# A change to a kernel

A Trainium2 kernel in raw Bass. Each change is traced through the code before it is run; then its result is given, and at the end why.

## The inputs

The reference program's inputs, by name, type and shape:

~~~text
x: float32 [8, 256, 512]
ctx_512: float32 [8, 256, 128]
L0_attn_w_in: float32 [2048, 512]
L0_attn_w_out: float32 [512, 1024]
L0_attn_conv_w: float32 [1024, 1, 4]
L0_attn_conv_b: float32 [1024]
L0_attn_D: float32 [1024]
L0_xattn_Wq: float32 [512, 512]
L0_xattn_Wkv_expand: float32 [1024, 128]
L0_xattn_Wout: float32 [512, 512]
L0_ffn_W_router: float32 [512, 8]
L0_ffn_We_gate: float32 [8, 512, 352]
L0_ffn_We_up: float32 [8, 512, 352]
L0_ffn_We_down: float32 [8, 352, 512]
L0_ffn_Ws_gate: float32 [512, 704]
L0_ffn_Ws_up: float32 [512, 704]
L0_ffn_Ws_down: float32 [704, 512]
~~~

## The kernel

This version passes the check below. Parts that the changes do not touch are left out, as marked.

~~~python
from contextlib import ExitStack
import concourse.bass as bass
from concourse import mybir
F32 = mybir.dt.float32
F32R = mybir.dt.float32r
BF16 = mybir.dt.bfloat16
I32 = mybir.dt.int32
U32 = mybir.dt.uint32
ALU = mybir.AluOpType
ACT = mybir.ActivationFunctionType
AX_X = mybir.AxisListType.X
P = 128
B, S, D = 8, 256, 512
# ... lines 14 to 17 left out
TILES = GT // P
DC = D // P
DI = 1024
JC = DI // P
TAPS = 4
EPS = 1e-5
def three_pass(pe, out, a_hi, a_lo, b_hi, b_lo, first, last):
    pe.matmul(out, a_hi, b_lo, start=first, stop=False)
    pe.matmul(out, a_lo, b_hi, start=False, stop=False)
    return pe.matmul(out, a_hi, b_hi, start=False, stop=last)
# ... lines 28 to 33 left out
        self.sq = sb(name + "_ln_sq", [P, n])
        self.mean = sb(name + "_ln_mean", [P, n])
        self.sq_eps = sb(name + "_ln_sq_eps", [P, n])
        self.diff_sq = sb(name + "_ln_diff_sq", [P, n])
        self.var = sb(name + "_ln_var", [P, n])
        self.power = sb(name + "_ln_power", [P, n])
        self.rstd = sb(name + "_ln_rstd", [P, n])
def moments(dve, x, ln, step, base, var_done):
    for k in range(ln.n + 3):
        moments_step(dve, x, ln, k, step, base, var_done)
def moments_step(dve, x, ln, k, step, base, var_done):
    n, s = ln.n, ln.stats
    if 0 <= k < n:
        dve.bn_stats(s[:, k], x[:, k]).then_inc(step, 1)
    if k == n:
        dve.wait_ge(step, base + n)
        dve.tensor_tensor(ln.sum[:], s[:, :, 1], s[:, :, 4], ALU.add).then_inc(step, 1)
        dve.tensor_tensor(ln.diff[:], s[:, :, 1], s[:, :, 4], ALU.subtract).then_inc(step, 1)
        dve.tensor_tensor(ln.sq[:], s[:, :, 2], s[:, :, 5], ALU.add).then_inc(step, 1)
    if k == n + 1:
        dve.wait_ge(step, base + n + 3)
        dve.tensor_scalar(ln.mean[:], ln.sum[:], 0.5, None, ALU.mult).then_inc(step, 1)
        dve.tensor_scalar(ln.sq_eps[:], ln.sq[:], 1.0 / D, EPS, ALU.mult, ALU.add).then_inc(step, 1)
        dve.scalar_tensor_tensor(ln.diff_sq[:], ln.diff[:], 0.25, ln.diff[:], ALU.mult, ALU.mult).then_inc(step, 1)
    if k == n + 2:
        dve.wait_ge(step, base + n + 6)
        dve.tensor_tensor(ln.var[:], ln.sq_eps[:], ln.diff_sq[:], ALU.add).then_inc(var_done, 1)
def gated_conv(nc, x_t, x_tok, w_in, w_out, conv_w, conv_b, gain, x1_dram, arena, following, x1, ln, ident,
               xt_next, ctx_t, ctx_next):
    with ExitStack() as ctx:
        def sb(name, shape, dt=F32):
            return ctx.enter_context(nc.sbuf_tensor(name, shape, dt))
        def sem(name):
            return ctx.enter_context(nc.semaphore(name))
        w_raw = sb("a_w_raw", [P, 2, 1024])
        half = JC * DC * 2 * P
# ... lines 70 to 74 left out
        bias = sb("a_bias", [P, JC])
# ... lines 76 to 85 left out
        ps_proj = ctx.enter_context(nc.psum_tensor("a_ps_proj", [P, 2, 2, GT], F32))
        ps_out = ctx.enter_context(nc.psum_tensor("a_ps_out", [P, TILES, D], F32))
# ... lines 88 to 108 left out
        ln_step = sem("a_ln_step")
        ln_const = sem("a_ln_const")
        var_done = sem("a_var_done")
        rstd_done = sem("a_rstd_done")
# ... lines 113 to 184 left out
        def _(act):
# ... lines 186 to 207 left out
            def group(g):
                for j in range(JC):
                    xcj = xc[:, j % 2].rearrange("p b s -> p (b s)")
                    act.wait_ge(proj_done, JC * g + j + 1)
                    act.activation(xcj, ps_proj[:, j % 2, 0], ACT.Identity,
                                   scale=taps[:, j, TAPS - 1:TAPS], bias=bias[:, j:j + 1]).then_inc(tap_last, 1)
# ... lines 214 to 231 left out
        def _(dve):
            dve.sem_inc(conv_done, BANKS)
            for c in range(DC):
                dve.wait_ge(x_hi_done, c + 1)
                dve.tensor_tensor(x_lo[:, c], x_raw[:, c], x_hi[:, c].bitcast(F32), ALU.subtract).then_inc(first_lo_done, 1)
            dve.wait_ge(consts_loaded, 48)
            def h_rest(g, j):
                dve.wait_ge(h_hi_done, JC * g + j + 1)
                dve.tensor_tensor(h_lo[:, j], hf[:, j % 2], h_hi[:, j].bitcast(F32), ALU.subtract).then_inc(h_lo_done, 1)
            def conv(g):
                for j in range(JC):
# ... lines 243 to 254 left out
                    dve.scalar_tensor_tensor(hf[:, j % 2], xc[:, j % 2].rearrange("p b s -> p (b s)"),
                                             dgain[:, j:j + 1], sg[:, j % 2], ALU.mult, ALU.mult).then_inc(h_done, 1)
# ... lines 257 to 262 left out
            with dve.Fori(0, GROUPS - 1) as g:
# ... lines 264 to 267 left out
                dve.wait_ge(rstd_done, g + 1)
                dve.wait_ge(x1_stored, 16 * g)
                for t in range(TILES):
                    dve.tensor_scalar(x1[:, t], xt[:, t], ln.mean[:, t:t + 1], ln.rstd[:, t:t + 1],
                                      ALU.subtract, ALU.mult).then_inc(x1_ready, 1)
# ... lines 273 to 276 left out
        def _(pe):
            pe.wait_ge(first_lo_done, DC)
            with pe.Fori(0, GROUPS) as g:
                pe.wait_ge(x_lo_done, g)
                for j in range(JC):
                    pe.wait_ge(w_lo_done, j + 1)
                    for side, free in ((0, conv_done), (1, gate_free)):
                        pe.wait_ge(free, JC * g + j + 1)
                        for c in range(DC):
                            mm = three_pass(pe, ps_proj[:, j % 2, side], wi_hi[:, j, c, side], wi_lo[:, j, c, side],
                                            x_hi[:, c], x_lo[:, c], c == 0, c == DC - 1)
                    mm.then_inc(proj_done, 1)
                pe.wait_ge(w_lo_done, W_UNITS)
                pe.wait_ge(out_free, TILES * g)
                for j in range(JC):
                    pe.wait_ge(h_lo_done, JC * g + j + 1)
                    for t in range(TILES):
                        mm = three_pass(pe, ps_out[:, t], h_hi[:, j, t * P:(t + 1) * P], h_lo[:, j, t * P:(t + 1) * P],
                                        wo_hi[:, j], wo_lo[:, j], j == 0, j == JC - 1)
                        if j == JC - 1:
                            mm.then_inc(out_done, 1)
HEADS = 16
HD = D // HEADS
HC = P // HD
# ... lines 301 to 303 left out
class CrossWeights:
    def __init__(self, arena, w_q, w_kv, w_o):
        n = DC * D
        h = n // 2
        at = [arena[:, k:k + size] for k, size in ((0, n), (n, n), (2 * n, n), (3 * n, n), (4 * n, h), (4 * n + h, h))]
# ... lines 309 to 313 left out
def cross_attention(nc, x1_dram, ctx_t, weights, x2_dram, left_ln, ident, xt, c_raw, res, ln, spare, split_dram):
    with ExitStack() as ctx:
        def sb(name, shape, dt=F32):
            return ctx.enter_context(nc.sbuf_tensor("b_" + name, shape, dt))
        def sem(name):
            return ctx.enter_context(nc.semaphore("b_" + name))
        def pair(name):
            return [sem(name + "_even"), sem(name + "_odd")]
        wq_hi, wq_lo, wkv_hi, wkv_lo = weights.q_hi, weights.q_lo, weights.kv_hi, weights.kv_lo
        wo_hi, wo_lo = weights.o_hi, weights.o_lo
        UH = HEADS // 2
        UC = DC // 2
        BT = S // P
        K_ROWS = 3 * HD
        M_ROWS = K_ROWS + 2
# ... lines 329 to 335 stand in the diff
        c_lo = sb("c_lo", [P, 2, S], F32R)
        split = spare[:, 0:16 * S].rearrange("p (u s c t) -> p u s c t", u=2, s=4, c=UC)
        a_hi = spare[:, 16 * S:20 * S].rearrange("p (c t) -> p c t", c=DC)
        a_lo = spare[:, 20 * S:24 * S].rearrange("p (c t) -> p c t", c=DC)
        sk = sb("sk", [P, 2, 2, UH, S], F32R)
        sq = sb("sq", [P, 2, 2, UH, S], F32R)
# ... lines 342 to 352 stand in the diff
        ps_x = ctx.enter_context(nc.psum_tensor("b_ps_x", [P, 2, 512], F32))
        ps_o = ctx.enter_context(nc.psum_tensor("b_ps_o", [P, 2, 512], F32))
        consts = sem("consts")
        inputs_loaded = pair("inputs_loaded")
        res_loaded = pair("res_loaded")
        c_hi_done = sem("c_hi_done")
        c_lo_done = sem("c_lo_done")
# ... lines 360 to 366 stand in the diff
        s_ready = sem("s_ready")
        max_done = sem("max_done")
# ... lines 369 to 380 stand in the diff
        out_ready = sem("out_ready")
        out_added = sem("out_added")
        ln_step = sem("ln_step")
        var_done = sem("var_done")
        rstd_done = sem("rstd_done")
        normed_done = sem("normed_done")
# ... lines 387 to 392 stand in the diff
            return tile[:, BT * (b % GB):BT * (b % GB) + BT]
        def rows_of(dram, b):
            return dram[b // GB][:, BT * (b % GB):BT * (b % GB) + BT]
        def x_count(b, u):
            return 6 * b + u + 1
        def k_count(b, u):
# ... lines 399 to 404 stand in the diff
        @block.sync
        def _(sp):
            def store_k(b, u):
                sp.wait_ge(xkq_lo_done, k_count(b, u))
# ... lines 409 to 421 stand in the diff
                    for r, s in enumerate(parts):
                        sp.dma_start(into[r * HD:(r + 1) * HD, b % 2, u].rearrange("p (c h) t -> p c h t", c=UC).bitcast(F32),
                                     split_dram[u, s].rearrange("(h r) (c t) -> r c h t", h=HC, c=UC).bitcast(F32))\
                            .then_inc(stack_loaded[u], 16)
# ... lines 426 to 432 stand in the diff
                    sp.wait_ge(normed_stored, 16)
                sp.dma_start(half(xt, b), rows_of(x1_dram, b)).then_inc(inputs_loaded[b % 2], 16)
                sp.wait_ge(c_lo_done, b - 1)
                sp.dma_start(c_raw[:, (b % 2) * S:(b % 2 + 1) * S],
                             ctx_t[b // GB][:, (b % 2) * S:(b % 2 + 1) * S]).then_inc(inputs_loaded[b % 2], 16)
            def load_res(b):
                sp.dma_start(half(res, b), rows_of(x1_dram, b)).then_inc(res_loaded[b % 2], 16)
            for t in range(FIRST_T, END_T):
                if 0 <= t - 2 < NORMED:
                    sp.wait_ge(normed_done, TILES + BT * (t - 2) + BT)
                    sp.dma_start(rows_of(x2_dram, t - 2), half(res, t - 2)).then_inc(normed_stored, 16)
                if real(t):
                    load_peaks(t, 1)
                if 2 <= t + 4 < B:
# ... lines 447 to 449 left out
                if t == -1:
                    sp.wait_ge(normed_done, TILES)
                    sp.dma_start(x1_dram[LAST], res[:]).then_inc(normed_stored, 16)
# ... lines 453 to 468 left out
            sp.wait_ge(xkq_ready, x_count(B - 1, 1))
# ... lines 470 to 473 left out
        def _(pool):
            def context(b):
                pool.wait_ge(c_hi_done, b + 1)
                pool.tensor_tensor(c_lo[:, b % 2], c_raw[:, (b % 2) * S:(b % 2 + 1) * S], c_hi[:, b % 2].bitcast(F32),
                                   ALU.subtract).then_inc(c_lo_done, 1)
            def cut(b, u, i):
                h = UH * u + i
                pool.wait_ge(exp_done, order(b, u, i) + 1)
# ... lines 482 to 516 stand in the diff
            def context(b):
                if b >= 2:
                    act.wait_ge(inputs_loaded[b % 2], 32 * (b // 2))
                    act.wait_ge(v_ready, 2 * (b - 2) + 2)
                act.activation(c_hi[:, b % 2], c_raw[:, (b % 2) * S:(b % 2 + 1) * S], ACT.Copy).then_inc(c_hi_done, 1)
            def turned(b, u):
                act.wait_ge(xkq_ready, x_count(b, u))
                if b:
                    act.wait_ge(xkq_ready, q_count(b - 1, 1))
                act.activation(x_hi[:, UC * u:UC * u + UC].rearrange("p c t -> p (c t)"), ps_pj[:, u], ACT.Copy)\
                    .then_inc(xkq_hi_done, 1)
# ... lines 528 to 534 stand in the diff
                act.activation(split[:, u, QH].rearrange("p c t -> p (c t)"), ps_pj[:, 1], ACT.Copy).then_inc(xkq_hi_done, 1)
# ... lines 536 to 562 stand in the diff
                            queries(b, 0)
                else:
                    if real(b):
                        if i == 0:
                            keys(b, 1)
                        if i == 4:
                            queries(b, 1)
                    if real(t + 1):
                        if i == 5:
# ... lines 572 to 598 stand in the diff
                dve.wait_ge(xkq_hi_done, x_count(b, u))
                cs = slice(UC * u, UC * u + UC)
                dve.tensor_tensor(x_lo[:, cs].rearrange("p c t -> p (c t)"), ps_pj[:, u],
                                  x_hi[:, cs].rearrange("p c t -> p (c t)").bitcast(F32), ALU.subtract).then_inc(xkq_lo_done, 1)
            def keys(b, u):
                dve.wait_ge(xkq_hi_done, k_count(b, u))
                dve.tensor_tensor(split[:, u, KL].rearrange("p c t -> p (c t)"), ps_pj[:, u],
                                  split[:, u, KH].rearrange("p c t -> p (c t)").bitcast(F32), ALU.subtract)\
                    .then_inc(xkq_lo_done, 1)
            def queries(b, u):
                dve.wait_ge(xkq_hi_done, q_count(b, u))
                dve.tensor_tensor(split[:, u, QL].rearrange("p c t -> p (c t)"), ps_pj[:, 1],
                                  split[:, u, QH].rearrange("p c t -> p (c t)").bitcast(F32), ALU.subtract)\
# ... lines 612 to 616 left out
            def maxima(b, u, i):
# ... lines 618 to 621 left out
                for k, cols in ((0, slice(0, P)), (1, slice(P, 3 * P))):
# ... lines 623 to 625 left out
            def add(b, k):
                if k == 0:
                    dve.wait_ge(res_loaded[b % 2], 16 * (b // 2 + 1))
                dve.wait_ge(out_ready, 2 * b + k + 1)
                r = half(res, b)[:, k]
                dve.tensor_tensor(r, ps_pj[:, 0], r, ALU.add).then_inc(out_added, 1)
            def norm_step(b, k):
# ... lines 633 to 651 stand in the diff
                    if i < BT and 0 <= t - 2 < NORMED:
                        normed(t - 2, i)
                    if real(b):
# ... lines 655 to 660 left out
                    if i == 7 and real(o):
                        add(o, 0)
                else:
                    if real(b):
# ... lines 665 to 668 left out
                    if real(o):
                        if i == 2:
                            norm_step(o, 0)
                        if i == 3:
# ... lines 673 to 694 stand in the diff
                    peaks(0, 0)
            for t in range(0, B):
                for u in range(2):
                    for i in range(UH):
# ... lines 699 to 710 stand in the diff
        def _(pe):
            def turn(b, u):
                if u == 0:
# ... lines 714 to 723 left out
                for c in range(UC):
                    for k in range(BT):
                        mm = pe.transpose(ps_pj[:, u, c * S + k * P:c * S + (k + 1) * P],
                                          half(xt, b)[:, k, (UC * u + c) * P:(UC * u + c + 1) * P], ident[:])
                mm.then_inc(xkq_ready, 1)
            def keys(b, u):
# ... lines 730 to 734 left out
                for c in range(UC):
                    cols = slice((UC * u + c) * P, (UC * u + c + 1) * P)
                    mm = three_pass(pe, ps_pj[:, u, c * S:(c + 1) * S], wkv_hi[:, 0, cols], wkv_lo[:, 0, cols],
                                    c_hi[:, b % 2], c_lo[:, b % 2], True, True)
                mm.then_inc(xkq_ready, 1)
            def query(b, c):
# ... lines 741 to 745 left out
                for j in range(DC):
                    mm = three_pass(pe, ps_pj[:, 1, c % UC * S:(c % UC + 1) * S], wq_hi[:, j, cols], wq_lo[:, j, cols],
                                    x_hi[:, j], x_lo[:, j], j == 0, j == DC - 1)
                if c % UC == UC - 1:
                    mm.then_inc(xkq_ready, 1)
            def value(b, k):
# ... lines 752 to 757 left out
                else:
                    if real(t + 2):
                        pe.wait_ge(xkq_lo_done, q_count(t + 2, 1))
                    else:
                        pe.wait_ge(v_done, 2 * t + 2)
                rows = slice(k * P, (k + 1) * P)
                three_pass(pe, ps_pj[:, k], c_hi[:, b % 2, rows], c_lo[:, b % 2, rows], wkv_hi[:, 1], wkv_lo[:, 1],
# ... lines 765 to 781 stand in the diff
                    mm = three_pass(pe, ps_pj[:, 0], a_hi[:, c, rows], a_lo[:, c, rows], wo_hi[:, c], wo_lo[:, c],
                                    c == 0, c == DC - 1)
                if part == 1:
                    mm.then_inc(out_ready, 1)
            def scores(b, u, i):
# ... lines 787 to 791 left out
                q, k = (s[0:K_ROWS, b % 2, u, i] for s in (sq, sk))
                for r in range(BT):
                    mm = pe.matmul(ps_s[:, n % 2, r * P:(1 + 2 * r) * P], q[:, r * P:(r + 1) * P], k[:, 0:(r + 1) * P],
                                   start=True, stop=True)
                mm.then_inc(s_ready, 1)
            def peaks(b, u):
# ... lines 798 to 812 stand in the diff
                for r in range(BT):
                    mm = pe.matmul(ps_x[:, i % 2, 2 * r * P:(2 + r) * P], k[:, r * P:(r + 1) * P], q[:, r * P:S],
                                   start=True, stop=True)
# ... lines 816 to 837 stand in the diff
                    if real(b):
                        if i == 0:
                            turn(b, 0)
# ... lines 841 to 845 left out
                    if real(o) and i in (5, 6):
                        out(o, 0, i - 5)
                else:
                    if real(b):
# ... lines 850 to 857 left out
            for u in range(2):
                for i in range(UH):
                    fill(-2, u, i)
            for i in range(UH):
                fill(-1, 0, i)
            for i in range(UH):
                scores(0, 0, i)
                fill(-1, 1, i)
            for i in range(UH):
# ... lines 867 to 869 left out
            for t in range(0, B):
                for u in range(2):
                    for i in range(UH):
# ... lines 873 to 884 stand in the diff
E_N = 8
DE = 352
DS = 704
# ... lines 888 to 890 left out
S_ROWS = [slice(0, P)] * (S_UNITS - 1) + [slice(P - HALF, P)]
SLOTS = 256
# ... lines 893 to 895 left out
NT = T // P
# ... lines 897 to 904 left out
class Shared:
# ... lines 906 to 939 left out
        self.ps_x = psum("s_ps_x", [P, 2, GT], F32)
# ... lines 941 to 947 left out
    def turn(self, pe, xt, ident, n, c):
        pe.wait_ge(self.x_lo_done, DC * n + c + 1)
        for t in range(TILES):
            mm = pe.transpose(self.ps_x[:, c % 2, t * P:(t + 1) * P], xt[:, t, c * P:(c + 1) * P], ident[:])
        mm.then_inc(self.x_ready, 1)
    def x_round(self, act, n, c):
        act.wait_ge(self.x_ready, DC * n + c + 1)
        act.activation(self.x_hi[:, c], self.ps_x[:, c % 2], ACT.Copy).then_inc(self.x_hi_done, 1)
# ... lines 956 to 959 left out
    def hidden(self, pe, n, u, x_done=None):
        pe.wait_ge(self.h_done, self.U * n + max(0, u - 1))
        for s, column in ((0, u * P), (1, DS + HALF + u * P)):
            if s == 1 and u == self.U - 1:
                break
            at = slice(column, column + P)
            for c in range(DC):
                if x_done is not None and s == 0:
                    pe.wait_ge(self.x_lo_done, self.BANKS + DC * x_done + c + 1)
                mm = three_pass(pe, self.ps_h[:, u % 2, s], self.gu_hi[:, c, at], self.gu_lo[:, c, at],
                                self.x_hi[:, c], self.x_lo[:, c], c == 0, c == DC - 1)
        mm.then_inc(self.h_ready, 1)
    def gate(self, act, n, u):
# ... lines 973 to 979 left out
        act.activation(self.h_hi[rows, u], self.hf[rows, u % 2], ACT.Copy).then_inc(self.h_hi_done, 1)
    def up(self, dve, n, u):
# ... lines 982 to 984 left out
        dve.tensor_tensor(self.hf[rows, u % 2], self.ps_h[rows, u % 2, 0 if u == self.U - 1 else 1], self.sg[rows, u % 2],
                          ALU.mult).then_inc(self.h_done, 1)
# ... lines 987 to 989 left out
    def down(self, pe, n, t):
        pe.wait_ge(self.out_free, TILES * n + t + 1)
        for u, rows in enumerate(S_ROWS):
            pe.wait_ge(self.h_lo_done, self.U * n + u + 1)
            mm = three_pass(pe, self.ps_out[:, t % 2], self.h_hi[rows, u, t * P:(t + 1) * P],
# ... lines 995 to 1000 left out
def route(nc, x2_dram, w_router, sums, ln, ident, shared, w_gate_up, w_down, we_gate_up, we_down, raw, xg, x2_rows,
          kept, x_next, rt):
    with ExitStack() as ctx:
        def sb(name, shape, dt=F32):
            return ctx.enter_context(nc.sbuf_tensor("r_" + name, shape, dt))
        def sem(name):
            return ctx.enter_context(nc.semaphore("r_" + name))
        xt = (x_next, sb("xt", [P, TILES, D]))
        before = sb("before", [P, P])
        ones = sb("ones", [P, P])
# ... lines 1011 to 1020 left out
        keep = sb("keep", [P, E_N, NT])
# ... lines 1022 to 1028 left out
        pick = sb("pick", [P, 2, NT, E_N])
# ... lines 1030 to 1035 left out
        base = sb("base", [P, E_N])
# ... lines 1037 to 1052 left out
        consts = sem("consts")
# ... lines 1054 to 1061 left out
        ln_step = sem("ln_step")
        var_done = sem("var_done")
        rstd_done = sem("rstd_done")
# ... lines 1065 to 1083 left out
        LAST = GROUPS - 1
# ... lines 1085 to 1330 left out
def experts(nc, x2_rows, w_gate_up, w_down, y_dram, ident, raw, xg, x2_first, x2_next, y, y_stored, rt):
    with ExitStack() as ctx:
        def sb(name, shape, dt=F32):
            return ctx.enter_context(nc.sbuf_tensor("e_" + name, shape, dt))
        def sem(name):
            return ctx.enter_context(nc.semaphore("e_" + name))
        U = len(E_UNITS)
        HALVES = 2
# ... lines 1339 to 1352 left out
        ps_h = ctx.enter_context(nc.psum_tensor("e_ps_h", [P, U, 2, SLOTS], F32))
        ps_x = ctx.enter_context(nc.psum_tensor("e_ps_x", [P, HALVES, HC2, SLOTS], F32))
# ... lines 1355 to 1573 left out
        def sb(name, shape, dt=F32):
            return ctx.enter_context(nc.sbuf_tensor("c_" + name, shape, dt))
        def sem(name):
            return ctx.enter_context(nc.semaphore("c_" + name))
        res = sb("res", [P, TILES, D])
# ... lines 1579 to 1595 left out
        ln_step = sem("ln_step")
        var_done = sem("var_done")
        rstd_done = sem("rstd_done")
        out_ready = sem("out_ready")
# ... lines 1600 to 1696 left out
            def normalize(g):
                dve.wait_ge(rstd_done, g + 1)
                for t in range(TILES):
                    dve.tensor_scalar(res[:, t], res[:, t], ln.mean[:, t:t + 1], ln.rstd[:, t:t + 1],
                                      ALU.subtract, ALU.mult).then_inc(out_ready, 1)
# ... lines 1702 to 1771 left out
    split = nc.dram_tensor("qk_split", (2, 4, P, 2 * S), F32R, kind="Internal").ap()
# ... lines 1773 to 1776 left out
        def sb(name, shape, dt=F32):
            return ctx.enter_context(nc.sbuf_tensor("f_" + name, shape, dt))
# ... lines 1779 to 1849 left out
~~~

## The check

Each version is built for the chip and then run in the instruction-level simulator with its race detector on. The run must end, and the outputs must be finite and agree with the reference within bounds. A version can fail by a data race, a semaphore race, a deadlock, NaN or inf, wrong values, a read of memory that it has not written, or a refusal by the build. The simulator fills memory that was never written with NaN and refuses most reads of bytes that still belong to an earlier tile.

## Change 1, to the kernel above

~~~diff
--- before.py
+++ after.py
@@ -329,7 +329,8 @@
         LAST = GROUPS - 1
         KH, KL, QH, QL = range(4)
         mask = sb("mask", [P, 3 * P])
-        ones = sb("ones", [P, HD])
+        pick = sb("pick", [P, HC, HD])
+        spread = sb("spread", [P, HC, P], F32R)
         x_hi = sb("x_hi", [P, DC, S], F32R)
         x_lo = sb("x_lo", [P, DC, S], F32R)
         c_hi = sb("c_hi", [P, 2, S], F32R)
@@ -342,11 +343,14 @@
         v = sb("v", [P, 2, BT, D])
         dump = sb("dump", [P, 2, 3 * P])
         peak = sb("peak", [P, 2, BT, UH])
-        m_hi = sb("m_hi", [UH, 2, S], F32R)
-        m_lo = sb("m_lo", [UH, 2, S], F32R)
+        m_split = sb("m_split", [HD + UH, 2, S], F32R)
+        m_hi, m_lo = m_split[0:UH], m_split[HD:HD + UH]
         pt = sb("pt", [P, HEADS, 3 * P])
-        rinv = sb("rinv", [P, 2, S])
+        rinv = sb("rinv", [P, S])
+        r_hi = sb("r_hi", [P, S], F32R)
+        r_lo = sb("r_lo", [P, S], F32R)
         a_raw = sb("a_raw", [P, DC, S])
+        left_bias = sb("left_bias", [P, TILES])
         bln = Moments(sb, "x2", BT)
         ps_pj = ctx.enter_context(nc.psum_tensor("b_ps_pj", [P, 2, 512], F32))
         ps_s = ctx.enter_context(nc.psum_tensor("b_ps_s", [P, 2, 512], F32))
@@ -360,7 +364,7 @@
         xkq_ready = sem("xkq_ready")
         xkq_hi_done = sem("xkq_hi_done")
         xkq_lo_done = sem("xkq_lo_done")
-        split_stored = pair("split_stored")
+        split_stored = sem("split_stored")
         stack_loaded = pair("stack_loaded")
         v_ready = sem("v_ready")
         v_done = sem("v_done")
@@ -369,12 +373,14 @@
         m_ready = sem("m_ready")
         m_hi_done = sem("m_hi_done")
         m_lo_done = sem("m_lo_done")
-        m_loaded = pair("m_loaded")
+        m_loaded = sem("m_loaded")
         e_ready = sem("e_ready")
         exp_done = sem("exp_done")
         cut_done = sem("cut_done")
-        o_ready = sem("o_ready")
-        rinv_done = sem("rinv_done")
+        sums_o_ready = sem("sums_o_ready")
+        rinv_lo_done = sem("rinv_lo_done")
+        r_hi_o_kept = sem("r_hi_o_kept")
+        spread_ready = sem("spread_ready")
         a_raw_done = sem("a_raw_done")
         a_hi_done = sem("a_hi_done")
         a_lo_done = sem("a_lo_done")
@@ -387,6 +393,7 @@
         normed_stored = sem("normed_stored")
         FIRST_T, END_T = -2, B + 1
         NORMED = B - GB
+        spread_from = a_raw[:, 0:2].rearrange("p a t -> p (a t)").rearrange("p (c h m) -> p c h m", c=HC, h=HC)
         def real(b):
             return 0 <= b < B
         def half(tile, b):
@@ -399,6 +406,18 @@
             return 6 * b + 3 + 2 * u
         def q_count(b, u):
             return 6 * b + 4 + 2 * u
+        def sums_count(b):
+            return 3 * b + 1
+        def o_count(b, u):
+            return 3 * b + 2 + u
+        def inverse_count(b):
+            return 2 * b + 1
+        def inverse_lo_count(b):
+            return 2 * b + 2
+        def r_hi_count(b):
+            return 1 + 3 * b + 1
+        def o_kept_count(b, u):
+            return 1 + 3 * b + 2 + u
         def order(b, u, i):
             return HEADS * b + UH * u + i
         block = ctx.enter_context(nc.Block())
@@ -409,13 +428,13 @@
                 if b:
                     sp.wait_ge(stack_loaded[u], 96 * b)
                 sp.dma_start(split_dram[u, KH:KL + 1].rearrange("s p n -> p s n").bitcast(F32),
-                             split[:, u, KH:KL + 1].rearrange("p s c t -> p s (c t)").bitcast(F32)).then_inc(split_stored[u], 16)
+                             split[:, u, KH:KL + 1].rearrange("p s c t -> p s (c t)").bitcast(F32)).then_inc(split_stored, 16)
             def store_q(b, u):
                 sp.wait_ge(xkq_lo_done, q_count(b, u))
                 sp.dma_start(split_dram[u, QH:QL + 1].rearrange("s p n -> p s n").bitcast(F32),
-                             split[:, u, QH:QL + 1].rearrange("p s c t -> p s (c t)").bitcast(F32)).then_inc(split_stored[u], 16)
+                             split[:, u, QH:QL + 1].rearrange("p s c t -> p s (c t)").bitcast(F32)).then_inc(split_stored, 16)
             def load_stack(b, u):
-                sp.wait_ge(split_stored[u], 32 * (b + 1))
+                sp.wait_ge(split_stored, 32 * (2 * b + u + 1))
                 if b >= 2:
                     sp.wait_ge(e_ready, order(b - 2, u, UH - 1) + 1)
                 for into, parts in ((sk, (KH, KL, KH)), (sq, (QL, QH, QH))):
@@ -426,7 +445,7 @@
             def load_peaks(b, u):
                 sp.wait_ge(m_lo_done, 2 * b + u + 1)
                 for r, m in ((K_ROWS, m_hi), (K_ROWS + 1, m_lo)):
-                    sp.dma_start(sq[r:r + 1, b % 2, u].bitcast(F32), m[:, u].bitcast(F32)).then_inc(m_loaded[u], 16)
+                    sp.dma_start(sq[r:r + 1, b % 2, u].bitcast(F32), m[:, u].bitcast(F32)).then_inc(m_loaded, 16)
             def load_inputs(b):
                 sp.wait_ge(xkq_ready, x_count(b - 2, 1))
                 if b // GB == LAST:
@@ -482,35 +501,44 @@
                 diagonal = pt[:, h].rearrange("p (k n) -> p k n", n=P)[:, 0:3:2]
                 pool.affine_select(out=diagonal, in_=diagonal, compare_op=ALU.is_ge, fill=0.0, base=0,
                                    pattern=[[0, 2], [1, P]], channel_multiplier=-1).then_inc(cut_done, 1)
-            def rest(b, c):
-                pool.wait_ge(a_hi_done, DC * b + c + 1)
-                pool.tensor_tensor(a_lo[:, c], a_raw[:, c], a_hi[:, c].bitcast(F32), ALU.subtract).then_inc(a_lo_done, 1)
+            def rest(b, u):
+                pool.wait_ge(a_hi_done, 2 * b + u + 1)
+                cs = slice(UC * u, UC * u + UC)
+                pool.tensor_tensor(a_lo[:, cs], a_raw[:, cs], a_hi[:, cs].bitcast(F32), ALU.subtract).then_inc(a_lo_done, 1)
             context(0)
             pool.memset(mask[:], 0.0).then_inc(consts, 1)
             pool.memset(ln.power[:], -0.5).then_inc(consts, 1)
             pool.memset(bln.power[:], -0.5).then_inc(consts, 1)
-            pool.memset(ones[:], 1.0).then_inc(consts, 1)
-            pool.wait_ge(consts, 4)
+            pool.memset(pick[:], 0.0).then_inc(consts, 1)
+            pool.memset(a_raw[:, 0:2], 0.0).then_inc(consts, 1)
+            pool.wait_ge(consts, 5)
             for c in (0, 2):
                 pool.affine_select(out=mask[:, c * P:(c + 1) * P], in_=mask[:, c * P:(c + 1) * P], compare_op=ALU.is_ge,
                                    fill=MASKED, base=0, pattern=[[-1, P]], channel_multiplier=1).then_inc(consts, 1)
-            pool.wait_ge(var_done, 1)
-            pool.tensor_tensor(left_ln.rstd[:], left_ln.var[:], left_ln.power[:], ALU.pow).then_inc(rstd_done, 1)
+            for c in range(HC):
+                pool.memset(pick[:, c, c:HD:HC], 1.0).then_inc(consts, 1)
+            pool.affine_select(out=spread_from, in_=spread_from, compare_op=ALU.not_equal, fill=1.0, base=0,
+                               pattern=[[-1, HC], [-HD, HC], [0, HD]], channel_multiplier=1).then_inc(consts, 1)
+            pool.wait_ge(consts, 12)
             context(1)
             pool.wait_ge(c_lo_done, 2)
             pool.memset(sk[K_ROWS:M_ROWS].bitcast(F32), 1.0).then_inc(consts, 1)
-            pool.wait_ge(consts, 7)
+            pool.wait_ge(consts, 13)
+            pool.wait_ge(var_done, 1)
+            pool.tensor_tensor(left_ln.rstd[:], left_ln.var[:], left_ln.power[:], ALU.pow).then_inc(rstd_done, 1)
             for t in range(0, B):
                 if real(t + 2):
                     context(t + 2)
                 for u in range(2):
                     for i in range(UH):
                         cut(t, u, i)
+                        if t and u == 0 and i in (4, 5):
+                            rest(t - 1, i - 4)
                 if 0 <= t - 1 < NORMED:
                     pool.wait_ge(var_done, 1 + t)
                     pool.tensor_tensor(bln.rstd[:], bln.var[:], bln.power[:], ALU.pow).then_inc(rstd_done, 1)
-                for c in range(DC):
-                    rest(t, c)
+            for u in range(2):
+                rest(B - 1, u)
         @block.scalar
         def _(act):
             act.preload_act_table_set("exp_and_others")
@@ -528,7 +556,7 @@
             def keys(b, u):
                 act.wait_ge(xkq_ready, k_count(b, u))
                 if b:
-                    act.wait_ge(split_stored[u], 32 * b)
+                    act.wait_ge(split_stored, 32 * (2 * (b - 1) + u + 1))
                 act.activation(split[:, u, KH].rearrange("p c t -> p (c t)"), ps_pj[:, u], ACT.Copy).then_inc(xkq_hi_done, 1)
             def queries(b, u):
                 act.wait_ge(xkq_ready, q_count(b, u))
@@ -536,27 +564,33 @@
             def peaks(b, u):
                 act.wait_ge(m_ready, 2 * b + u + 1)
                 if b:
-                    act.wait_ge(m_loaded[u], 32 * b)
+                    act.wait_ge(m_loaded, 32 * (2 * (b - 1) + u + 1))
                 act.activation(m_hi[:, u], ps_o[0:UH, 1 - u, 0:S], ACT.Copy).then_inc(m_hi_done, 1)
             def values(b, k):
                 act.wait_ge(v_ready, 2 * b + k + 1)
                 if b >= 2:
-                    act.wait_ge(o_ready, DC * (b - 1))
+                    act.wait_ge(sums_o_ready, o_count(b - 2, 1))
                 act.activation(v[:, b % 2, k], ps_pj[:, k], ACT.Copy).then_inc(v_done, 1)
             def exponent(b, u, i):
                 act.wait_ge(e_ready, order(b, u, i) + 1)
                 if b and u == 0 and i == 0:
-                    act.wait_ge(o_ready, DC * b)
+                    act.wait_ge(sums_o_ready, o_count(b - 1, 1))
                 act.activation(pt[:, UH * u + i], ps_x[:, i % 2, 0:3 * P], ACT.Exp, scale=SCALE).then_inc(exp_done, 1)
             def fill(t, u, i):
                 b = t + 2
                 if u == 0:
                     if real(b):
                         if i == 0:
-                            context(b)
+                            if b != 1:
+                                context(b)
                             turned(b, 0)
                         if i == 1:
                             turned(b, 1)
+                            if b == 0:
+                                context(1)
+                                act.wait_ge(consts, 12)
+                                act.activation(spread[:], spread_from.rearrange("p c h m -> p c (h m)"), ACT.Copy)\
+                                    .then_inc(r_hi_o_kept, 1)
                         if i == 2:
                             keys(b, 0)
                         if i == 4:
@@ -572,27 +606,48 @@
                             values(t + 1, 0)
                         if i == 6:
                             values(t + 1, 1)
+            def keep(b):
+                act.wait_ge(rinv_lo_done, inverse_count(b))
+                if b:
+                    act.wait_ge(spread_ready, 2 * b)
+                act.activation(r_hi[:], rinv[:], ACT.Copy).then_inc(r_hi_o_kept, 1)
+                for u in range(2):
+                    act.wait_ge(sums_o_ready, o_count(b, u))
+                    if b:
+                        act.wait_ge(a_lo_done, 2 * (b - 1) + u + 1)
+                    act.activation(a_raw[:, UC * u:UC * u + UC].rearrange("p c t -> p (c t)"), ps_o[:, u], ACT.Copy)\
+                        .then_inc(r_hi_o_kept, 1)
+            def attended(b, u):
+                act.wait_ge(a_raw_done, 2 * b + u + 1)
+                if b:
+                    act.wait_ge(out_ready, 2 * b)
+                cs = slice(UC * u, UC * u + UC)
+                act.activation(a_hi[:, cs], a_raw[:, cs], ACT.Copy).then_inc(a_hi_done, 1)
             for t in range(FIRST_T, END_T - 1):
                 if t < 0:
                     for u in range(2):
                         for i in range(UH):
                             fill(t, u, i)
                     if t == -1:
+                        act.wait_ge(ln_step, TILES + 7)
+                        for k in range(TILES):
+                            act.activation(res[:, k], res[:, k], ACT.Identity, scale=left_ln.rstd[:, k:k + 1],
+                                           bias=left_bias[:, k:k + 1]).then_inc(normed_done, 1)
                         peaks(0, 0)
                     continue
                 for u in range(2):
                     for i in range(UH):
                         exponent(t, u, i)
                         fill(t, u, i)
-                        if i == 1 and u == 0:
+                        if i == 4 and u == 0:
                             peaks(t, 1)
                         if i == 1 and u == 1 and real(t + 1):
                             peaks(t + 1, 0)
-                for c in range(DC):
-                    act.wait_ge(a_raw_done, DC * t + c + 1)
-                    if t:
-                        act.wait_ge(out_ready, 2 * t)
-                    act.activation(a_hi[:, c], a_raw[:, c], ACT.Copy).then_inc(a_hi_done, 1)
+                        if t and u == 0 and i in (2, 3):
+                            attended(t - 1, i - 2)
+                keep(t)
+            for u in range(2):
+                attended(B - 1, u)
         @block.vector
         def _(dve):
             def turned(b, u):
@@ -633,19 +688,21 @@
                 if 0 <= b < NORMED:
                     if k < BT:
                         dve.wait_ge(out_added, 2 * b + k + 1)
-                    moments_step(dve, half(res, b), bln, k, ln_step, TILES + 6 + (BT + 6) * b, var_done)
+                    moments_step(dve, half(res, b), bln, k, ln_step, TILES + 7 + (BT + 6) * b, var_done)
             def normed(b, k):
                 dve.wait_ge(rstd_done, 1 + b + 1)
                 r = half(res, b)[:, k]
                 dve.tensor_scalar(r, r, bln.mean[:, k:k + 1], bln.rstd[:, k:k + 1], ALU.subtract, ALU.mult)\
                     .then_inc(normed_done, 1)
-            def normalize(b, c):
-                dve.wait_ge(o_ready, DC * b + c + 1)
-                if b:
-                    dve.wait_ge(a_lo_done, DC * (b - 1) + c + 1)
-                dve.reciprocal(rinv[:, c % 2], ps_o[:, c % 2, S:2 * S]).then_inc(rinv_done, 1)
-                dve.wait_ge(rinv_done, DC * b + c + 1)
-                dve.tensor_tensor(a_raw[:, c], ps_o[:, c % 2, 0:S], rinv[:, c % 2], ALU.mult).then_inc(a_raw_done, 1)
+            def invert(b):
+                dve.wait_ge(sums_o_ready, sums_count(b))
+                dve.reciprocal(rinv[:], ps_x[:, 0, 0:S]).then_inc(rinv_lo_done, 1)
+                dve.wait_ge(r_hi_o_kept, r_hi_count(b))
+                dve.tensor_tensor(r_lo[:], rinv[:], r_hi[:].bitcast(F32), ALU.subtract).then_inc(rinv_lo_done, 1)
+            def normalize(b, u):
+                dve.wait_ge(spread_ready, 2 * b + u + 1)
+                a = a_raw[:, UC * u:UC * u + UC].rearrange("p c t -> p (c t)")
+                dve.tensor_tensor(a, ps_o[:, u], a, ALU.mult).then_inc(a_raw_done, 1)
             def fill(t, u, i):
                 b, o = t + 2, t - 1
                 if u == 0:
@@ -673,22 +730,21 @@
                             add(o, 1)
                         if i >= 4:
                             norm_step(o, i - 3)
-            def left_sums():
-                moments(dve, res, left_ln, ln_step, 0, var_done)
-                dve.wait_ge(rstd_done, 1)
-                for k in range(TILES):
-                    dve.tensor_scalar(res[:, k], res[:, k], left_ln.mean[:, k:k + 1], left_ln.rstd[:, k:k + 1],
-                                      ALU.subtract, ALU.mult).then_inc(normed_done, 1)
             for u in range(2):
                 for i in range(UH):
                     fill(-2, u, i)
-            left_sums()
             for i in range(UH):
                 fill(-1, 0, i)
-            dve.wait_ge(consts, 6)
+                if i == 1:
+                    moments(dve, res, left_ln, ln_step, 0, var_done)
+            dve.wait_ge(consts, 12)
             for i in range(UH):
                 maxima(0, 0, i)
                 fill(-1, 1, i)
+                if i == 3:
+                    dve.wait_ge(rstd_done, 1)
+                    dve.scalar_tensor_tensor(left_bias[:], left_ln.mean[:], -1.0, left_ln.rstd[:], ALU.mult, ALU.mult)\
+                        .then_inc(ln_step, 1)
             for i in range(UH):
                 maxima(0, 1, i)
                 if i == 2:
@@ -699,12 +755,15 @@
                         if real(t + 1):
                             maxima(t + 1, u, i)
                         fill(t, u, i)
-                        if u == 0 and i == 1:
+                        if t and u == 0 and i in (2, 3):
+                            normalize(t - 1, i - 2)
+                        if u == 0 and i == 5:
                             peaks(t, 1)
                         if u == 1 and i == 2 and real(t + 1):
                             peaks(t + 1, 0)
-                for c in range(DC):
-                    normalize(t, c)
+                invert(t)
+            for u in range(2):
+                normalize(B - 1, u)
             for k in range(BT):
                 add(B - 1, k)
         @block.tensor
@@ -765,17 +824,15 @@
                            True, True).then_inc(v_ready, 1)
             def out(b, k, part):
                 t = b + 1
+                pe.wait_ge(a_lo_done, 2 * b + part + 1)
                 if part == 0:
                     if k == 1:
                         pe.wait_ge(out_added, 2 * b + 1)
                     elif real(t + 2):
-                        pe.wait_ge(a_lo_done, DC * (b + 1))
                         pe.wait_ge(xkq_lo_done, k_count(t + 2, 0))
                     elif t < B:
-                        pe.wait_ge(a_lo_done, DC * (b + 1))
                         pe.wait_ge(v_done, 2 * t + 1)
                     else:
-                        pe.wait_ge(a_lo_done, DC * (b + 1))
                         pe.wait_ge(out_added, 2 * b)
                 rows = slice(k * P, (k + 1) * P)
                 for c in range(UC * part, UC * part + UC):
@@ -798,15 +855,17 @@
                 pe.wait_ge(max_done, order(b, u, UH - 1) + 1)
                 t = b if u == 1 else b - 1
                 if t >= 1:
-                    pe.wait_ge(a_raw_done, DC * (t - 1) + (3 if u == 1 else 4))
+                    pe.wait_ge(a_raw_done, 2 * (t - 1) + (1 if u == 1 else 2))
                 for r in range(BT):
                     mm = pe.transpose(ps_o[0:UH, 1 - u, r * P:(r + 1) * P], peak[:, u, r], ident[:])
                 mm.then_inc(m_ready, 1)
             def below_peak(b, u, i):
                 n = order(b, u, i)
                 if i == 0:
-                    pe.wait_ge(consts, 7)
-                    pe.wait_ge(m_loaded[u], 32 * (b + 1))
+                    pe.wait_ge(consts, 13)
+                    if b and u == 0:
+                        pe.wait_ge(rinv_lo_done, inverse_count(b - 1))
+                    pe.wait_ge(m_loaded, 32 * (2 * b + u + 1))
                 if n >= 2:
                     pe.wait_ge(exp_done, n - 1)
                 q, k = (s[0:M_ROWS, b % 2, u, i] for s in (sq, sk))
@@ -816,22 +875,40 @@
                 mm.then_inc(e_ready, 1)
             def attend(b):
                 pe.wait_ge(cut_done, HEADS * (b + 1))
+                for c in range(DC):
+                    for r in range(BT):
+                        for h in range(HC):
+                            mm = pe.matmul(ps_x[h * HD:(h + 1) * HD, 0, r * P:S], pick[:, c],
+                                           pt[:, HC * c + h, 2 * r * P:(2 + r) * P],
+                                           start=c == 0 and r == 0, stop=c == DC - 1 and r == BT - 1)
+                mm.then_inc(sums_o_ready, 1)
                 pe.wait_ge(v_done, 2 * b + 2)
                 for c in range(DC):
                     if c == 0:
                         pe.wait_ge(m_lo_done, 2 * b + 2)
-                    if c == 1 and real(b + 1):
+                    if c == UC and real(b + 1):
                         pe.wait_ge(m_lo_done, 2 * b + 3)
-                    if DC * b + c >= 2:
-                        pe.wait_ge(a_raw_done, DC * b + c - 1)
-                    for at in (0, S):
-                        for r in range(BT):
-                            for h in range(HC):
-                                head = HC * c + h
-                                w = v[:, b % 2, r, head * HD:(head + 1) * HD] if at == 0 else ones[:]
-                                mm = pe.matmul(ps_o[h * HD:(h + 1) * HD, c % 2, at + r * P:at + S], w,
-                                               pt[:, head, 2 * r * P:(2 + r) * P], start=r == 0, stop=r == BT - 1)
-                    mm.then_inc(o_ready, 1)
+                    if c % UC == 0 and b:
+                        pe.wait_ge(a_raw_done, 2 * (b - 1) + c // UC + 1)
+                    for r in range(BT):
+                        for h in range(HC):
+                            head = HC * c + h
+                            mm = pe.matmul(ps_o[h * HD:(h + 1) * HD, c // UC, c % UC * S + r * P:(c % UC + 1) * S],
+                                           v[:, b % 2, r, head * HD:(head + 1) * HD], pt[:, head, 2 * r * P:(2 + r) * P],
+                                           start=r == 0, stop=r == BT - 1)
+                    if c % UC == UC - 1:
+                        mm.then_inc(sums_o_ready, 1)
+            def spread_out(b):
+                pe.wait_ge(rinv_lo_done, inverse_lo_count(b))
+                if b == 0:
+                    pe.wait_ge(r_hi_o_kept, 1)
+                for u in range(2):
+                    pe.wait_ge(r_hi_o_kept, o_kept_count(b, u))
+                    for c in range(UC):
+                        to = ps_o[:, u, c * S:(c + 1) * S]
+                        pe.matmul(to, spread[:, UC * u + c], r_lo[:], start=True, stop=False)
+                        mm = pe.matmul(to, spread[:, UC * u + c], r_hi[:], start=False, stop=True)
+                    mm.then_inc(spread_ready, 1)
             def fill(t, u, i):
                 b, o = t + 2, t - 1
                 if u == 0:
@@ -873,12 +950,15 @@
                         if real(t + 1):
                             scores(t + 1, u, i)
                         below_peak(t, u, i)
-                        if u == 0 and i == 1:
+                        if t and u == 0 and i == 1:
+                            spread_out(t - 1)
+                        if u == 0 and i == 4:
                             peaks(t, 1)
                         if u == 1 and i == 1 and real(t + 1):
                             peaks(t + 1, 0)
                         fill(t, u, i)
                 attend(t)
+            spread_out(B - 1)
             for k in range(BT):
                 for part in range(2):
                     out(B - 1, k, part)
~~~

### Trace

1. Hunks in the diff's order.
   - Tiles: `ones` becomes `pick` and `spread`; `m_hi`, `m_lo` become views of `m_split`; `rinv` is halved; `r_hi`, `r_lo`, `left_bias` are new.
   - Semaphores: `split_stored` and `m_loaded` go from pairs to singles; `sums_o_ready`, `rinv_lo_done`, `r_hi_o_kept`, `spread_ready` replace two.
   - `spread_from` is a view of `a_raw[:, 0:2]`; count helpers are added.
   - SP: new counts for stores, stacks, peaks.
   - Pool: `rest` per half, new constants, the left rstd moved.
   - Act: early `context(1)`, `spread`, `keep`, `attended`, left normalization, `peaks(t, 1)` at i=4.
   - DVE: `invert`, `normalize` per half, `left_bias`, moments moved, base TILES+7.
   - PE: sums into `ps_x` bank 0, values into `ps_o`, `spread_out`, new waits.

2. Space and semaphores. Old bytes per partition: 128+4096+2048 = 6272. New: 512+2048+2048+3072 plus TILES·4, about 7.7 KB, so growth is near 1.4 KB; the total cannot be formed. Semaphores: two freed by the pairs, two removed, four added, so level.

3. Constants. Five memsets, `wait_ge(consts, 5)`; two selects make 7, four `pick` memsets 11, the `spread_from` select 12, `sk` 13. Waits of 12 and 13 match, all increments being Pool's. PE reads `pick` only after `below_peak` waited 13. Act waits 12 before reading `spread_from`. Does Pool reach 12? It first needs `c_hi_done` 1, which Act gives at i=0 of t=-2. Closed. `context(1)` on Act moves earlier; it had no wait in its old place either, and the line that loads its `c_raw` half is left out.

4. Arithmetic of the sums. `pick[:, c, c:HD:HC]` is 1 at m = c, c+4, ..., so row 32h+m of `ps_x` bank 0 gets the sum of head 4(m%4)+h. `start=c == 0 and r == 0` occurs once per quadrant h, over columns 0:256; r=1 adds into 128:256. The Trainium skill says a first matmul clears the bank for the quadrants written, and h occupies one quadrant, so the four groups are independent. All 128 rows are written, hence the reciprocal reads no stale row. `spread` has 1 where p = c+32h for every m, so output row 32h+m gets the inverse for head 4c+h, which is `a_raw[:, c]`'s head. Right.

5. `ps_x` bank 0 ownership. `attend(b)` waits `cut_done` 16(b+1), after every exponent. The next writer, `below_peak(b+1, 0, 0)`, waits `rinv_lo_done` 2b+1, the reciprocal. Closed.

6. `ps_o` banks. `attend` waits `m_lo_done` 2b+2 for bank 0, and at c=2 waits 2b+3 for bank 1, plus `a_raw_done` 2(b-1)+1 and +2. Sums increment to 3b+1, c=1 to 3b+2, c=3 to 3b+3, matching `o_count`. The group c=1 starts in c=0's bank and clears its bits, but c=0 is complete and data stays. `spread_out` waits `o_kept_count(b, u)`, so Act has emptied that bank. PE `peaks(t, 1)` writes bank 0 after `a_raw_done` 2(t-1)+1; `peaks(t+1, 0)` writes bank 1 after 2(t-1)+2. No two engines share a bank unordered.

7. `a_raw`, `rinv`, `r_hi`, `r_lo` reuse. `r_hi_o_kept`: 1 for `spread`, then per b values 3b+2, 3b+3, 3b+4; helpers agree at b=0 (2,3,4) and b=7 (23,24,25). `keep` waits `spread_ready` 2b before `r_hi`, and `a_lo_done` 2(b-1)+u+1 before `a_raw`. `r_lo` is rewritten after `normalize(b-1, 1)`, which waited `spread_ready` 2b. `rinv` is rewritten after the earlier `r_lo` waited for `r_hi`, which covers Act's read, and after the same `spread_ready` 2b wait, which PE raises behind `rinv_lo_done` 2(b-1)+2 and so behind `r_lo`'s own read. `normalize` has one PSUM input; its SBUF input arrives through `spread_ready`. `attended` waits `out_ready` 2b before `a_hi`, and Pool's `a_lo` follows `a_hi_done`. `out` waits 2b+part+1. The `a_raw` start (memset, select, Act read, Act overwrite) stays ordered: `keep(0)` waits `sums_o_ready`, which comes behind `cut_done` and so behind Act's later `exp_done`.

8. Can single `m_loaded` be met by later increments? `load_peaks(b, 1)` needs `m_lo` from PE `peaks(b, 1)` at i=4, after `below_peak(b, 0, 0)` waited 32(2b+1). `load_peaks(b+1, 0)` follows `below_peak(b, 1, 0)`, which waited 32(2b+2). So each pair has landed before the next is issued, heeding the Trainium skill's warning about DMAs sharing a semaphore. For `split_stored`, `load_stack(b, u)` waits the full total on SP; the call order is left out, and the printed counts 32(2b+u+1) fit stores of u=0, load, stores of u=1.

9. `ln_step`: moments give TILES+6, `left_bias` TILES+7, on which Act waits; the later base is TILES+7. Act computes res·rstd − mean·rstd, which is right. `normed_done` now comes from Act, then DVE: does the wait for TILES mix? DVE `normed(0)` follows `out_added`, itself behind residual loads and periods 0 and 1, after Act's four. Closed on the printed lines.

10. Deadlock in the prologue. SP at t=-1 waits `normed_done` TILES, now after Act's whole fill(-1). Act there needs `keys(1, 1)`: `split_stored` 64, stores of b=0; and `left_bias`, after `maxima(0, 0, 3)`, needing the stack of b=0. Would those be issued before SP's wait? In the passing code, SP's iteration t begins with `load_peaks(t, 1)`, needing DVE past `maxima(t+1, 0, 1)`, so the u=0 stack of t+1 comes from iteration t-1, which for b=0 is t=-2. The u=1 stores' exact place is left out.

11. Deadlock in period t=1: `spread_out(0)` at PE i=1 needs `keep(0)` and `invert(0)`, both at the end of period 0. `normalize` at DVE i=2,3 feeds `attended` at i=2,3, then `rest` after cuts 4 and 5. `out` at PE i=5 needs cut 4, whose `below_peak` is earlier; i=6 needs cut 5, also earlier. `peaks(1, 1)`: PE i=4 needs `normalize(0, 0)`; Act i=4; DVE i=5; used at u=1. At the end, t=7, `spread_out(7)`, `normalize(7)`, `attended(7)` (out_ready 14), `rest(7)`, `out(7)` chain forward. No cycle.

12. Legality. `m_split[32:40]` starts at a quadrant edge, and the `m_lo` writer is reached under the same name. Pool touches no PSUM. F32R `spread`, `r_hi`, `r_lo` are written as F32R by Act and DVE.

13. Weighing: no fault is established. The riskiest new access is the sums in `ps_x` bank 0, closed by `pe.wait_ge(rinv_lo_done, inverse_count(b - 1))`; the remaining doubt is SP's unprinted order. A pass is forecast.

Verdict before the run: it passes the check (chance of passing: 82 in 100).

### Result

The version passed the check. It also gave the right result on a Trainium2 chip.

## Why change 1 passed

A near version failed with a semaphore race:

~~~text
SemaphoreRace: Pool (I-1470) waits for semaphore $131 b_consts >= 13, which can be met by Activation (I-1794) (incremented it to 13) and also by Pool (I-1468) (incremented it to 14): on hardware the wait may pass after either.
~~~

From that version to this one (the hunks that bear on the fault; 11 others are left out):

~~~diff
--- before.py
+++ after.py
@@ -411,4 +407,16 @@
         def q_count(b, u):
             return 6 * b + 4 + 2 * u
+        def sums_count(b):
+            return 3 * b + 1
+        def o_count(b, u):
+            return 3 * b + 2 + u
+        def inverse_count(b):
+            return 2 * b + 1
+        def inverse_lo_count(b):
+            return 2 * b + 2
+        def r_hi_count(b):
+            return 1 + 3 * b + 1
+        def o_kept_count(b, u):
+            return 1 + 3 * b + 2 + u
         def order(b, u, i):
             return HEADS * b + UH * u + i
@@ -583,5 +591,5 @@
                                 act.wait_ge(consts, 12)
                                 act.activation(spread[:], spread_from.rearrange("p c h m -> p c (h m)"), ACT.Copy)\
-                                    .then_inc(consts, 1)
+                                    .then_inc(r_hi_o_kept, 1)
                         if i == 2:
                             keys(b, 0)
@@ -600,16 +608,14 @@
                             values(t + 1, 1)
             def keep(b):
-                act.wait_ge(rinv_done, b + 1)
+                act.wait_ge(rinv_lo_done, inverse_count(b))
                 if b:
                     act.wait_ge(spread_ready, 2 * b)
-                act.activation(r_hi[:], rinv[:], ACT.Copy).then_inc(r_hi_done, 1)
+                act.activation(r_hi[:], rinv[:], ACT.Copy).then_inc(r_hi_o_kept, 1)
                 for u in range(2):
-                    act.wait_ge(o_ready, 2 * b + u + 1)
+                    act.wait_ge(sums_o_ready, o_count(b, u))
                     if b:
                         act.wait_ge(a_lo_done, 2 * (b - 1) + u + 1)
-                    if b == 0 and u == 0:
-                        act.wait_ge(consts, 14)
                     act.activation(a_raw[:, UC * u:UC * u + UC].rearrange("p c t -> p (c t)"), ps_o[:, u], ACT.Copy)\
-                        .then_inc(o_kept, 1)
+                        .then_inc(r_hi_o_kept, 1)
             def attended(b, u):
                 act.wait_ge(a_raw_done, 2 * b + u + 1)
@@ -859,6 +865,6 @@
                     pe.wait_ge(consts, 13)
                     if b and u == 0:
-                        pe.wait_ge(rinv_done, b)
-                    pe.wait_ge(m_loaded[u], 32 * (b + 1))
+                        pe.wait_ge(rinv_lo_done, inverse_count(b - 1))
+                    pe.wait_ge(m_loaded, 32 * (2 * b + u + 1))
                 if n >= 2:
                     pe.wait_ge(exp_done, n - 1)
@@ -892,11 +898,11 @@
                                            start=r == 0, stop=r == BT - 1)
                     if c % UC == UC - 1:
-                        mm.then_inc(o_ready, 1)
+                        mm.then_inc(sums_o_ready, 1)
             def spread_out(b):
-                pe.wait_ge(r_lo_done, b + 1)
+                pe.wait_ge(rinv_lo_done, inverse_lo_count(b))
                 if b == 0:
-                    pe.wait_ge(consts, 14)
+                    pe.wait_ge(r_hi_o_kept, 1)
                 for u in range(2):
-                    pe.wait_ge(o_kept, 2 * b + u + 1)
+                    pe.wait_ge(r_hi_o_kept, o_kept_count(b, u))
                     for c in range(UC):
                         to = ps_o[:, u, c * S:(c + 1) * S]
~~~

The place most easily broken was the count on `consts`. Pool alone raises it here: 5 memsets, 2 mask selects, 4 `pick` memsets and the `spread_from` select make 12; the `sk` memset makes 13. Act only waits for 12, then writes `spread` and increments another semaphore: `.then_inc(r_hi_o_kept, 1)`.

In the near version that activation ended in `.then_inc(consts, 1)`. After 12, Act's `spread` and Pool's `sk` memset were unordered, so either could bring 13. The message shows this: Pool's wait for 13 can be met by Activation (to 13) or by Pool (to 14). Passing on Act's increment, it proves nothing about the `sk` memset. `pe.wait_ge(consts, 13)` had the same weakness: by itself it no longer showed that the `sk` rows were written. Whether PE's other waits covered that was not run.

The deciding rule is the message's: a wait must not be reachable by an increment that it does not count, unless that increment is ordered after the wait or after the increments that it counts. `r_hi_o_kept` is raised by Act alone: 1 for `spread`, then 3b+2, 3b+3, 3b+4, which the helpers' leading `1 +` matches. `spread_out` waits for 1 there instead of `consts` 14. `keep` drops its `consts` 14 wait; the overwrite of `a_raw` follows the `spread` read through `keep`'s wait on `sums_o_ready`, which comes behind `cut_done` and so behind Act's later `exp_done`. The simulator and a chip run both passed.

The trace in hindsight. Step 3 decided it: "all increments being Pool's", with 12 and 13 recounted correctly.

Step 10 is false in "SP's iteration t begins with `load_peaks(t, 1)`": from t=2, while t - 2 < NORMED, the wait on `normed_done` and the `x2_dram` store come first. Its t=-1 argument is unaffected.

Step 9's "Act's four" assumes TILES = 4, whose value is not printed. Steps 3, 8 and 10 left open the loading of `c_raw`, SP's call order and the place of the u=1 stores, all in left-out lines. The pass settles that these make no race or deadlock in the simulator.

Step 13 named the `ps_x` sums as riskiest; the near run broke on `consts`.

To carry over. When an added instruction on another engine signals through an existing setup semaphore, list every engine that increments it and check, for each wait, that every increment it does not count is ordered after the wait or after the increments it counts. Otherwise a wait may pass before the write it stands for.
